# A change to a kernel

A Trainium2 kernel in Tile for eight cores. Each change is traced through the code before it is run; then its result is given, and at the end why.

## The inputs

From the reference program:

~~~python
kernel_name = 'mk_conv_preact_d2_conv_nhwc512_r2_6c1608'
~~~

The reference program's inputs, by name, type and shape, before any split over the cores:

~~~text
x: bfloat16 [8, 32, 32, 256]
L0_conv_qkv_w: bfloat16 [768, 256]
L0_conv_qkv_b: bfloat16 [768]
L0_conv_bias_table: bfloat16 [225, 16]
L1_conv_W: bfloat16 [256, 256]
L1_conv_b: bfloat16 [256]
~~~

## The kernel

This version passes the check below.

~~~python
import numpy as np
import ml_dtypes
from concourse import mybir
import concourse.bass as bass
from concourse.masks import make_identity
from concourse.replica_groups import get_cc_xor_peer_info
ALU = mybir.AluOpType
ACT = mybir.ActivationFunctionType
BF = mybir.dt.bfloat16
F32 = mybir.dt.float32
GROUP = [list(range(8))]
def input_shard_spec():
    return {"x": (None, "hbm", ("core_a", "core_b"), None)}
def _consts():
    sel = np.zeros((128, 128), np.float32)
    for j in range(64):
        for w in range(2):
            sel[(7 - j // 8) * 15 + 7 - j % 8, w * 64 + j] = 1.0
    gm = np.kron(np.eye(16), np.full((8, 8), 1.0 / 8192.0)).astype(np.float32)
    half = (np.arange(128) % 32 < 16).astype(np.float32)
    f = np.zeros((128, 132), np.float32)
    f[:, :128] = gm
    f[:, 128] = half
    f[:, 129] = 1.0 - half
    f[:, 130] = 1e-5
    mask = np.zeros((8, 128, 64), np.float32)
    for core in range(8):
        for w in range(2):
            wr, wc = 2 * (core % 2) + w, core // 2
            reg = np.zeros((8, 8))
            if wr == 3:
                reg[4:, :] += 2
            if wc == 3:
                reg[:, 4:] += 1
            reg = reg.reshape(64)
            mask[core, w * 64:(w + 1) * 64] = -100.0 * (reg[:, None] != reg[None, :])
    return sel.astype(ml_dtypes.bfloat16), f, mask.astype(ml_dtypes.bfloat16)
def kernel(tc, ins, outs):
    nc = tc.nc
    out = outs[0]
    x = ins["x"]
    qkv_w, qkv_b = ins["L0_conv_qkv_w"], ins["L0_conv_qkv_b"]
    btab, lw, lb = ins["L0_conv_bias_table"], ins["L1_conv_W"], ins["L1_conv_b"]
    sel_np, fc_np, mask_np = _consts()
    sel_d = nc.inline_tensor(sel_np, name="c_sel")
    fc_d = nc.inline_tensor(fc_np, name="c_f32")
    mask_d = nc.inline_tensor(mask_np, name="c_mask")
    units = [(t, 1) for t in range(8)]
    db = [nc.dram_tensor(f"db{u}", [n, 32, 32, 256], BF) for u, (_, n) in enumerate(units)]
    pid = nc.sync.partition_id()
    with (
        tc.sbuf_pool(name="const", bufs=1) as cp,
        tc.sbuf_pool(name="work", bufs=2) as wp,
        tc.psum_pool(name="spsum", bufs=1) as sp,
        tc.psum_pool(name="wpsum", bufs=4) as pp,
    ):
        nc.scalar.preload_act_table_set("natural_log_exp_and_others")
        xs = cp.tile([128, 8, 256], BF, name="xs")
        xr = x.rearrange("t r c d -> (r c) t d")
        nc.sync.dma_start(out=xs[:, 0:4, :], in_=xr[:, 0:4, :])
        nc.scalar.dma_start(out=xs[:, 4:8, :], in_=xr[:, 4:8, :])
        ones_t = cp.tile([128, 1], BF, name="ones_t")
        nc.gpsimd.memset(ones_t[:], 1.0)
        onesr = cp.tile([1, 128], BF, name="onesr")
        nc.gpsimd.memset(onesr[:], 1.0)
        ident = cp.tile([128, 128], BF, name="ident")
        make_identity(nc, ident[:])
        vx = [cp.tile([128, 2, 16, 17], BF, name=f"vx{i}") for i in range(2)]
        for v in vx:
            nc.gpsimd.memset(v[:, :, :, 16:17], 1.0)
        wraw = cp.tile([128, 6, 256], BF, name="wraw")
        nc.sync.dma_start(out=wraw[:], in_=qkv_w.rearrange("(a p) c -> p a c", p=128))
        fc = cp.tile([128, 132], F32, name="fc")
        nc.sync.dma_start(out=fc[:], in_=fc_d[:])
        sel = cp.tile([128, 128], BF, name="sel")
        nc.sync.dma_start(out=sel[:], in_=sel_d[:])
        mk = cp.tile([128, 64], BF, name="mk")
        nc.sync.dma_start(out=mk[:], in_=mask_d[bass.ds(pid, 1)].rearrange("a p f -> (a p) f"))
        qb = cp.tile([1, 256], BF, name="qb")
        nc.sync.dma_start(out=qb[:], in_=bass.AP(tensor=qkv_b[:].tensor, offset=0, ap=[[0, 1], [1, 256]]))
        vb = cp.tile([128, 256], BF, name="vb")
        lraw = cp.tile([128, 2, 256], BF, name="lraw")
        lbr = cp.tile([1, 256], BF, name="lbr")
        bg = cp.tile([113, 1024], BF, name="bg")
        gm, m_e, m_o, eps = fc[:, 0:128], fc[:, 128:129], fc[:, 129:130], fc[:, 130:131]
        x1 = [cp.tile([128, 2, 256], BF, name=f"x1_{p}") for p in range(4)]
        xT = [cp.tile([128, 8, 128], BF, name=f"xT{h}") for h in range(2)]
        wT = [cp.tile([128, 768], BF, name=f"wT{h}") for h in range(2)]
        lT = cp.tile([128, 2, 256], BF, name="lT")
        bm = cp.tile([128, 4, 4, 64], BF, name="bm")
        rz = cp.tile([128, 8, 16], F32, name="rz")
        qs = cp.tile([128, 2], F32, name="qs")
        qp = cp.tile([1, 256], BF, name="qp")
        gat1 = cp.tile([128, 8, 32], F32, name="gat1")
        gat2 = [cp.tile([128, 8, 8], F32, name=f"gat2_{p}") for p in range(4)]
        st = {}
        def bank(name, dt=F32):
            return pp.tile([128, 512 if dt == F32 else 1024], dt, name=name, tag="wk")
        def gs_reduce(key, gat, n):
            s = wp.tile([128, n], F32, name=f"s{n}")
            st["red", key] = nc.vector.tensor_reduce(out=s[:], in_=gat[:].rearrange("p r f -> p f r"), axis=mybir.AxisListType.X, op=ALU.add)
            st["s", key] = s
        def gs_mm(key, n):
            ps = bank("gs")
            nc.tensor.matmul(ps[:, 0:n], lhsT=gm, rhs=st["s", key][:], start=True, stop=True)
            st["gs", key] = ps
        def gs_var(key, n):
            n2, ps = n // 2, st["gs", key]
            m = wp.tile([128, n2], F32, name=f"m{n}")
            nc.vector.tensor_copy(m[:], ps[:, 0:n2])
            v = wp.tile([128, n2], F32, name=f"v{n}")
            nc.vector.tensor_tensor(out=v[:], in0=m[:], in1=m[:], op=ALU.mult)
            nc.vector.tensor_tensor(out=v[:], in0=ps[:, n2:n], in1=v[:], op=ALU.subtract)
            st["mv", key] = (m, v)
        def gs_rstd(key, n):
            m, v = st["mv", key]
            r = wp.tile([128, n // 2], F32, name=f"r{n}")
            nc.scalar.activation(out=v[:], in_=v[:], func=ACT.Ln, bias=eps)
            nc.scalar.activation(out=r[:], in_=v[:], func=ACT.Exp, scale=-0.5)
            st["r", key] = r
        def gs_shift(key, n):
            m, _ = st["mv", key]
            b = wp.tile([128, n // 2], F32, name=f"b{n}")
            nc.vector.scalar_tensor_tensor(out=b[:], in0=m[:], scalar=-1.0, in1=st["r", key][:], op0=ALU.mult, op1=ALU.mult)
            st["b", key] = b
        with tc.collective(
            replica_groups=GROUP,
            shared_outs=[d[:] for d in db] + [gat1[:]] + [g[:] for g in gat2],
            sems=13,
        ) as cc, tc.manual_schedule():
            sq = [cp.tile([128, n, 256], BF, name=f"sq{k}") for k, n in enumerate((4, 2, 2))]
            nc.vector.tensor_tensor(out=sq[0][:], in0=xs[:, 0:4, :], in1=xs[:, 0:4, :], op=ALU.mult)
            nc.vector.tensor_tensor(out=sq[1][:], in0=xs[:, 4:6, :], in1=xs[:, 4:6, :], op=ALU.mult)
            nc.scalar.activation(out=sq[2][:], in_=xs[:, 6:8, :], func=ACT.Square)
            stat1_ps = bank("stat1")
            xTp = [sp.tile([128, 1024], BF, name=f"xTp{h}", offset=2048 * h) for h in range(2)]
            wTp = [sp.tile([128, 1024], BF, name=f"wTp{h}", offset=4096 + 2048 * h) for h in range(2)]
            def stat1(s, k, t0, n, off):
                for t in range(t0, t0 + n):
                    for hf in range(2):
                        col = k * 16 + hf * 8 + t
                        nc.tensor.matmul(stat1_ps[:, col:col + 1], lhsT=s[:, t - off, hf * 128:(hf + 1) * 128], rhs=ones_t[:], start=True, stop=True)
            def xtr(hf, ts):
                for t in ts:
                    nc.tensor.transpose(xTp[hf][:, t * 128:(t + 1) * 128], xs[:, t, hf * 128:(hf + 1) * 128], ident[:])
            stat1(xs, 0, 0, 4, 0)
            xtr(0, range(4))
            stat1(sq[0], 1, 0, 4, 0)
            stat1(xs, 0, 4, 4, 0)
            stat1(sq[1], 1, 4, 2, 4)
            stat1(sq[2], 1, 6, 2, 6)
            st1 = cp.tile([128, 32], F32, name="st1")
            nc.vector.tensor_copy(st1[:], stat1_ps[:, 0:32])
            inc = cc.remote_dma_broadcast_einops(gat1[:], st1[:], remote_sem=cc.sems[0], repeat="R p f -> S p R f")
            cc.wait_inc(cc.sems[0], inc, acquire=[gat1[:]])
            bsrc = btab[:, :].tensor
            for lo, n in ((0, 112), (112, 1)):
                nc.gpsimd.dma_start(
                    out=bg[lo:lo + n, :].rearrange("p (a b) -> p a b", a=8),
                    in_=bass.AP(tensor=bsrc, offset=lo * 16, ap=[[16, n], [240, 8], [1, 128]]))
            nc.gpsimd.dma_start(out=vb[:], in_=bass.AP(tensor=qkv_b[:].tensor, offset=512, ap=[[0, 128], [1, 256]]))
            nc.gpsimd.dma_start(out=lraw[:], in_=lw.rearrange("(a p) c -> p a c", p=128))
            nc.gpsimd.dma_start(out=lbr[:], in_=bass.AP(tensor=lb[:].tensor, offset=0, ap=[[0, 1], [1, 256]]))
            def fill(n):
                ps = bank("fill")
                for _ in range(n):
                    nc.tensor.matmul(ps[:, 0:256], lhsT=ident[:], rhs=xs[:, 0, :], start=True, stop=True)
            def wtr(hf):
                for a in range(6):
                    c0 = (a // 2) * 256
                    if a < 4:
                        dst = wTp[hf][:, c0:c0 + 256].rearrange("p (tt g e) -> p g tt e", tt=2, g=4)[:, 2 * (a % 2):2 * (a % 2) + 2]
                        idn = ident[:].rearrange("p (g tt e) -> p g tt e", g=2, tt=2)
                    else:
                        dst = wTp[hf][:, a * 128:(a + 1) * 128]
                        idn = ident[:]
                    nc.tensor.transpose(dst, wraw[:, a, hf * 128:(hf + 1) * 128], idn)
            xtr(0, range(4, 8))
            nc.scalar.copy(xT[0][:], xTp[0][:].rearrange("p (t k) -> p t k", t=8))
            xtr(1, range(8))
            nc.vector.tensor_copy(xT[1][:], xTp[1][:].rearrange("p (t k) -> p t k", t=8))
            wtr(0)
            fill(4)
            nc.scalar.copy(wT[0][:, 256:768], wTp[0][:, 256:768])
            gs_reduce("g1", gat1, 32)
            gs_mm("g1", 32)
            gs_var("g1", 32)
            wtr(1)
            fill(6)
            gs_rstd("g1", 32)
            nc.vector.tensor_scalar(out=wT[0][:, 0:256], in0=wTp[0][:, 0:256], scalar1=0.25, scalar2=None, op0=ALU.mult)
            gs_shift("g1", 32)
            r1, b1 = st["r", "g1"], st["b", "g1"]
            def xn_stage(p, engs):
                xn = cp.tile([128, 2, 256], BF, name=f"xn{p}")
                st[p, "xn"] = xn
                for k, (hf, im) in enumerate(((0, 0), (1, 0), (0, 1), (1, 1))):
                    c = hf * 8 + 2 * p + im
                    o, i = xn[:, hf, im * 128:(im + 1) * 128], xT[hf][:, 2 * p + im, :]
                    if engs[k] == "A":
                        nc.scalar.activation(out=o, in_=i, func=ACT.Identity, scale=r1[:, c:c + 1], bias=b1[:, c:c + 1])
                    else:
                        e = nc.gpsimd if engs[k] == "P" else nc.vector
                        e.tensor_scalar(out=o, in0=i, scalar1=r1[:, c:c + 1], scalar2=b1[:, c:c + 1], op0=ALU.mult, op1=ALU.add)
            def proj(p, names="kq"):
                xn = st[p, "xn"]
                for nm in names:
                    base = 256 if nm == "k" else 0
                    dst = bank(nm)
                    st[p, nm + "ps"] = dst
                    for tt in range(2):
                        for hf in range(2):
                            w = wT[hf][:, base + tt * 128:base + (tt + 1) * 128]
                            nc.tensor.matmul(dst[:, tt * 256:(tt + 1) * 256], lhsT=w, rhs=xn[:, hf, :], start=(hf == 0), stop=(hf == 1))
            def proj_v(p):
                xn = st[p, "xn"]
                psv = bank("v")
                st[p, "vps"] = psv
                for im in range(2):
                    for hf in range(2):
                        nc.tensor.matmul(psv[:, im * 256:(im + 1) * 256], lhsT=xn[:, hf, im * 128:(im + 1) * 128], rhs=wT[hf][:, 512:768], start=(hf == 0), stop=(hf == 1))
            def evac_k(p):
                keo = wp.tile([128, 2, 512], BF, name="keo")
                st[p, "keo"] = keo
                for eo, m in enumerate((m_e, m_o)):
                    nc.scalar.activation(out=keo[:, eo, :], in_=st[p, "kps"][:], func=ACT.Copy, scale=m)
            def evac_q(p):
                q = wp.tile([128, 2, 256], BF, name="q")
                st[p, "q"] = q
                nc.vector.tensor_tensor(out=q[:], in0=st[p, "qps"][:].rearrange("p (a b) -> p a b", a=2), in1=qs[:, :, None].to_broadcast([128, 2, 256]), op=ALU.add)
            def evac_v(p):
                nc.vector.tensor_tensor(
                    out=vx[p % 2][:, :, :, 0:16], in0=st[p, "vps"][:].rearrange("p (a h d) -> p a h d", a=2, h=16),
                    in1=vb[:].rearrange("p (h d) -> p h d", h=16)[:, None].to_broadcast([128, 2, 16, 16]), op=ALU.add)
            def scores(p):
                sb = sp.tile([128, 4, 2, 4, 64], F32, name="sb", offset=0)
                st[p, "sb"] = sb
                keo, q = st[p, "keo"], st[p, "q"]
                for c in range(4):
                    for g in range(4):
                        nc.tensor.matmul(
                            sb[c * 32:(c + 1) * 32, g].rearrange("p a b c -> p a (b c)"), lhsT=ident[g * 32:(g + 1) * 32, g * 32:(g + 1) * 32],
                            rhs=bm[g * 32:(g + 1) * 32, c].rearrange("p h i -> p (h i)")[:, None, :].to_broadcast([32, 2, 256]),
                            start=True, stop=False, skip_group_check=True)
                for im in range(2):
                    for tt in range(2):
                        for eo in range(2):
                            for w in range(2):
                                for g in range(4):
                                    o = tt * 256 + im * 128 + w * 64
                                    nc.tensor.matmul(
                                        sb[w * 64:(w + 1) * 64, g, im, tt * 2 + eo, :],
                                        lhsT=keo[g * 32:(g + 1) * 32, eo, o:o + 64],
                                        rhs=q[g * 32:(g + 1) * 32, tt, im * 128 + w * 64:im * 128 + w * 64 + 64],
                                        start=False, stop=True, skip_group_check=True)
            def expo(p, im):
                at = wp.tile([128, 4, 4, 64], BF, name=f"at{im}")
                st[p, "at", im] = at
                nc.scalar.activation(out=at[:], in_=st[p, "sb"][:, :, im], func=ACT.Exp)
            def av_mm(p, ph):
                if ph == 0:
                    for im in range(2):
                        st[p, "av", im] = bank("av")
                for h in range(16):
                    for im in range(2):
                        w = ph ^ im
                        at = st[p, "at", im]
                        nc.tensor.matmul(
                            st[p, "av", im][w * 64:(w + 1) * 64, h * 17:h * 17 + 17],
                            lhsT=at[w * 64:(w + 1) * 64, h // 4, h % 4, :],
                            rhs=vx[p % 2][w * 64:(w + 1) * 64, im, h, :],
                            start=True, stop=True)
            def norm(p, im):
                t = 2 * p + im
                a3 = st[p, "av", im][:, 0:272].rearrange("p (h d) -> p h d", h=16)
                y = wp.tile([128, 256], BF, name="y")
                nc.vector.reciprocal(rz[:, t, :], a3[:, :, 16])
                nc.vector.tensor_tensor(out=y[:].rearrange("p (h d) -> p h d", h=16), in0=a3[:, :, 0:16], in1=rz[:, t, :, None].to_broadcast([128, 16, 16]), op=ALU.mult)
                nc.vector.tensor_tensor(out=x1[p][:, im, :], in0=y[:], in1=xs[:, t, :], op=ALU.add)
            def squares(p, eng):
                sq1 = wp.tile([128, 2, 256], BF, name="sq1")
                st[p, "sq1"] = sq1
                eng.tensor_tensor(out=sq1[:], in0=x1[p][:], in1=x1[p][:], op=ALU.mult)
            def stats2(p):
                ps = bank("st2p")
                for k, src in enumerate((x1[p], st[p, "sq1"])):
                    for im in range(2):
                        for hf in range(2):
                            c = k * 4 + hf * 2 + im
                            nc.tensor.matmul(ps[:, c:c + 1], lhsT=src[:, im, hf * 128:(hf + 1) * 128], rhs=ones_t[:], start=True, stop=True)
                st2 = wp.tile([128, 8], F32, name="st2")
                nc.vector.tensor_copy(st2[:], ps[:, 0:8])
                inc = cc.remote_dma_broadcast_einops(gat2[p][:], st2[:], remote_sem=cc.sems[1 + p], repeat="R p f -> S p R f")
                cc.wait_inc(cc.sems[1 + p], inc, acquire=[gat2[p][:]])
            def x1_tr(p):
                ps = bank("x1T", BF)
                st[p, "x1T"] = ps
                for im in range(2):
                    for hf in range(2):
                        j = hf * 2 + im
                        nc.tensor.transpose(ps[:, j * 128:(j + 1) * 128], x1[p][:, im, hf * 128:(hf + 1) * 128], ident[:])
            def x1_norm(p, im, engs):
                if im == 0:
                    st[p, "x1n"] = wp.tile([128, 2, 256], BF, name="x1n")
                x1n, r2, b2, x1T = st[p, "x1n"], st["r", p], st["b", p], st[p, "x1T"]
                for hf in range(2):
                    j = hf * 2 + im
                    o, i = x1n[:, hf, im * 128:(im + 1) * 128], x1T[:, j * 128:(j + 1) * 128]
                    if engs[hf] == "A":
                        nc.scalar.activation(out=o, in_=i, func=ACT.Identity, scale=r2[:, j:j + 1], bias=b2[:, j:j + 1])
                    else:
                        nc.vector.tensor_scalar(out=o, in0=i, scalar1=r2[:, j:j + 1], scalar2=b2[:, j:j + 1], op0=ALU.mult, op1=ALU.add)
            def linear(p, im):
                x1n = st[p, "x1n"]
                if im == 0:
                    st[p, "h"] = bank("h")
                h = st[p, "h"][:, im * 256:(im + 1) * 256]
                nc.tensor.matmul(h, lhsT=onesr[:], rhs=lbr[:], start=True, stop=False)
                for hf in range(2):
                    nc.tensor.matmul(h, lhsT=x1n[:, hf, im * 128:(im + 1) * 128], rhs=lT[:, hf, :], start=False, stop=(hf == 1))
            def send(unit, o):
                t0, n = units[unit]
                for arm in tc.SwitchCoreId(engines=[mybir.EngineType.Pool], n=128):
                    r = arm.logical % 8
                    pe = get_cc_xor_peer_info(arm.logical, r)
                    dst = db[unit][:, (r % 2) * 16:(r % 2) * 16 + 16, (r // 2) * 8:(r // 2) * 8 + 8, :].rearrange("n r c d -> r c n d")
                    cc.remote_dma(dst, o, remote_sem=cc.sems[5 + unit], pid=pe.peer_pid, routing_id=pe.peer_routing_id, dma_engine_mask=pe.peer_dma_mask)
                    if r == 0:
                        k = sum(bin(get_cc_xor_peer_info(arm.logical + k, k).peer_dma_mask).count("1") for k in range(8))
                        cc.wait_inc(cc.sems[5 + unit], k, acquire=[db[unit][:]])
            def store(t, after=None):
                d = nc.sync.dma_start(
                    out=out[t].rearrange("h w c -> (h w c)").rearrange("(a b) -> a b", a=64),
                    in_=db[t][0].rearrange("h w c -> (h w c)").rearrange("(a b) -> a b", a=64), cond=(pid == 0))
                if after is not None:
                    tc.add_manual_dep(
                        d.ins, after.ins.name, mybir.DependencyInfo(mybir.DependencyClass.Sync, mybir.DependencyReason.DATA),
                        reason="the statistics go ahead of the image")
            def lif(p, im):
                t = 2 * p + im
                h = st[p, "h"][:, im * 256:(im + 1) * 256]
                u = wp.tile([128, 256], F32, name=f"u{im}")
                st["u", t] = u
                if t == 0:
                    nc.vector.tensor_copy(u[:], h)
                else:
                    nc.vector.scalar_tensor_tensor(out=u[:], in0=st["v"][:], scalar=0.5, in1=h, op0=ALU.mult, op1=ALU.add)
                if t < 7:
                    v = wp.tile([128, 256], F32, name="vs")
                    nc.vector.scalar_tensor_tensor(out=v[:], in0=u[:], scalar=2.0, in1=u[:], op0=ALU.is_lt, op1=ALU.mult)
                    st["v"] = v
            def spike(p, im, eng):
                t = 2 * p + im
                u = st["u", t]
                o = wp.tile([128, 256], BF, name=f"o{im}")
                if eng is nc.gpsimd:
                    spk = wp.tile([128, 256], BF, name="spk")
                    eng.tensor_scalar(out=spk[:], in0=u[:], scalar1=2.0, scalar2=None, op0=ALU.is_ge)
                    eng.tensor_tensor(out=o[:], in0=spk[:], in1=x1[p][:, im, :], op=ALU.add)
                else:
                    eng.scalar_tensor_tensor(out=o[:], in0=u[:], scalar=2.0, in1=x1[p][:, im, :], op0=ALU.is_ge, op1=ALU.add)
                send(t, o[:])
            xn_stage(0, "ADDP")
            nc.scalar.copy(wT[1][:, 256:768], wTp[1][:, 256:768])
            nc.vector.tensor_scalar(out=wT[1][:, 0:256], in0=wTp[1][:, 0:256], scalar1=0.25, scalar2=None, op0=ALU.mult)
            for half in range(2):
                ps = bank("bsel")
                for cc_ in range(2):
                    c = half * 2 + cc_
                    for k in range(2):
                        for g in range(4):
                            o = ps[g * 32:(g + 1) * 32, cc_ * 256:(cc_ + 1) * 256]
                            if k == 0:
                                nc.tensor.matmul(o, lhsT=sel[0:113, c * 32:(c + 1) * 32], rhs=bg[:].rearrange("p (i g h) -> p i g h", g=4, h=4)[:, :, g, :], start=True, stop=False, skip_group_check=True)
                            else:
                                nc.tensor.matmul(o, lhsT=ident[:, c * 32:(c + 1) * 32], rhs=mk[:, :, None].to_broadcast([128, 64, 4]), start=False, stop=True, skip_group_check=True)
                o, i = bm[:, half * 2:half * 2 + 2].rearrange("p c h i -> p c i h"), ps[:].rearrange("p (c i h) -> p c i h", c=2, h=4)
                if half == 0:
                    nc.scalar.copy(o, i)
                else:
                    nc.vector.tensor_copy(o, i)
            nc.gpsimd.tensor_copy(qp[:].rearrange("p (tt g e) -> p g tt e", tt=2, g=4), qb[:].rearrange("p (g tt e) -> p g tt e", tt=2, g=4))
            for p in range(1, 4):
                xn_stage(p, "PPPP")
            proj(0)
            proj_v(0)
            ps = bank("qsp")
            for tt in range(2):
                nc.tensor.matmul(ps[:, tt:tt + 1], lhsT=qp[:, tt * 128:(tt + 1) * 128], rhs=onesr[:, 0:1], start=True, stop=True)
            nc.vector.tensor_scalar(out=qs[:], in0=ps[:, 0:2], scalar1=0.25, scalar2=None, op0=ALU.mult)
            evac_k(0)
            evac_q(0)
            evac_v(0)
            for i in range(4):
                a, b = i - 1, i - 2
                scores(i)
                expo(i, 0)
                expo(i, 1)
                if i < 3:
                    proj(i + 1, "k")
                    evac_k(i + 1)
                if a >= 0:
                    stats2(a)
                if i == 3:
                    spike(0, 1, nc.gpsimd)
                if i < 3:
                    proj(i + 1, "q")
                    evac_q(i + 1)
                if i < 3:
                    proj_v(i + 1)
                av_mm(i, 0)
                if a >= 0:
                    gs_reduce(a, gat2[a], 8)
                    gs_mm(a, 8)
                if a == 2:
                    store(0, st["red", 2])
                    store(1, st["red", 2])
                if i < 3:
                    evac_v(i + 1)
                if b >= 0:
                    linear(b, 0)
                    linear(b, 1)
                if i == 0:
                    ltp = bank("ltp", BF)
                    for hf in range(2):
                        for k in range(2):
                            nc.tensor.transpose(ltp[:, hf * 256 + k * 128:hf * 256 + (k + 1) * 128], lraw[:, k, hf * 128:(hf + 1) * 128], ident[:])
                    nc.vector.tensor_copy(lT[:], ltp[:, 0:512].rearrange("p (a b) -> p a b", a=2))
                if a >= 0:
                    gs_var(a, 8)
                    gs_rstd(a, 8)
                av_mm(i, 1)
                norm(i, 0)
                if a >= 0:
                    x1_tr(a)
                    gs_shift(a, 8)
                    x1_norm(a, 0, "AA")
                if b >= 0:
                    lif(b, 0)
                    spike(b, 0, nc.gpsimd)
                norm(i, 1)
                squares(i, nc.vector)
                if a >= 0:
                    x1_norm(a, 1, "DD")
                if b >= 0:
                    lif(b, 1)
            linear(2, 0)
            linear(2, 1)
            stats2(3)
            spike(1, 1, nc.gpsimd)
            lif(2, 0)
            spike(2, 0, nc.vector)
            x1_tr(3)
            gs_reduce(3, gat2[3], 8)
            for t in range(2, 4):
                store(t, st["red", 3])
            gs_mm(3, 8)
            gs_var(3, 8)
            gs_rstd(3, 8)
            lif(2, 1)
            gs_shift(3, 8)
            x1_norm(3, 0, "AD")
            linear(3, 0)
            x1_norm(3, 1, "AD")
            linear(3, 1)
            spike(2, 1, nc.vector)
            store(4)
            store(5)
            lif(3, 0)
            spike(3, 0, nc.vector)
            store(6)
            lif(3, 1)
            spike(3, 1, nc.vector)
            store(7)
~~~

## The check

Each version is built for the chip and then run in the instruction-level simulator with its race detector on. The run must end, and the outputs must be finite and agree with the reference within bounds. A version can fail by a data race, a semaphore race, a deadlock, NaN or inf, wrong values, a read of memory that it has not written, or a refusal by the build. The simulator fills memory that was never written with NaN and refuses most reads of bytes that still belong to an earlier tile. Tile gives a tile its slot at its first write; tiles of one tag take their slots in the order in which the code first writes them, while other ready work may be reordered; a deadlock over slots is found when the kernel is built. The race detector takes semaphore waits and drains, with what follows from them, as order. Queue order serves between TensorE's matmuls and transposes, except in the row-tile case below; on another engine it does not order a compute instruction's write after an earlier compute instruction's read, whatever the distance. It also counts as data races, when nothing orders them, two engines on one PSUM bank and 32-partition quadrant, reads included; two matmuls from different row tiles of one tiling mode into one bank and quadrant; and two Pool instructions in which different Q7 cores both read or both write the same 16 partitions, the cores being counted from each operand's start partition. A wait on an engine's compute instruction covers its earlier compute instructions. Most reads of SBUF or PSUM bytes last written under another tensor's name are refused, padding included.

## Change 1, to the kernel above

~~~diff
--- before.py
+++ after.py
@@ -52,7 +52,7 @@
         tc.sbuf_pool(name="const", bufs=1) as cp,
         tc.sbuf_pool(name="work", bufs=2) as wp,
         tc.psum_pool(name="spsum", bufs=1) as sp,
-        tc.psum_pool(name="wpsum", bufs=4) as pp,
+        tc.psum_pool(name="wpsum", bufs=1) as pp,
     ):
         nc.scalar.preload_act_table_set("natural_log_exp_and_others")
         xs = cp.tile([128, 8, 256], BF, name="xs")
@@ -83,6 +83,7 @@
         lbr = cp.tile([1, 256], BF, name="lbr")
         bg = cp.tile([113, 1024], BF, name="bg")
         gm, m_e, m_o, eps = fc[:, 0:128], fc[:, 128:129], fc[:, 129:130], fc[:, 130:131]
+        xv = [cp.tile([128, 2, 256], BF, name=f"xv{p}") for p in range(4)]
         x1 = [cp.tile([128, 2, 256], BF, name=f"x1_{p}") for p in range(4)]
         xT = [cp.tile([128, 8, 128], BF, name=f"xT{h}") for h in range(2)]
         wT = [cp.tile([128, 768], BF, name=f"wT{h}") for h in range(2)]
@@ -94,14 +95,19 @@
         gat1 = cp.tile([128, 8, 32], F32, name="gat1")
         gat2 = [cp.tile([128, 8, 8], F32, name=f"gat2_{p}") for p in range(4)]
         st = {}
-        def bank(name, dt=F32):
-            return pp.tile([128, 512 if dt == F32 else 1024], dt, name=name, tag="wk")
+        place = {"q": "X", "av0": "X", "stat1": "X", "st2p": "Y", "av1": "Y", "qsp": "Y", "gs": 1, "k": 0, "h": "Z", "x1T": "Z", "ltp": "Z", "bsel1": "Z"}
+        def bank(name, dt=F32, at=None):
+            at = place.get(name, "W") if at is None else at
+            shape = [128, 512 if dt == F32 else 1024]
+            if isinstance(at, int):
+                return sp.tile(shape, dt, name=f"{name}_{at}", offset=2048 * at)
+            return pp.tile(shape, dt, name=name, tag=at)
         def gs_reduce(key, gat, n):
             s = wp.tile([128, n], F32, name=f"s{n}")
             st["red", key] = nc.vector.tensor_reduce(out=s[:], in_=gat[:].rearrange("p r f -> p f r"), axis=mybir.AxisListType.X, op=ALU.add)
             st["s", key] = s
         def gs_mm(key, n):
-            ps = bank("gs")
+            ps = bank("gs", at="Y" if key == "g1" else None)
             nc.tensor.matmul(ps[:, 0:n], lhsT=gm, rhs=st["s", key][:], start=True, stop=True)
             st["gs", key] = ps
         def gs_var(key, n):
@@ -229,9 +235,9 @@
                 st[p, "q"] = q
                 nc.vector.tensor_tensor(out=q[:], in0=st[p, "qps"][:].rearrange("p (a b) -> p a b", a=2), in1=qs[:, :, None].to_broadcast([128, 2, 256]), op=ALU.add)
             def evac_v(p):
-                nc.vector.tensor_tensor(
-                    out=vx[p % 2][:, :, :, 0:16], in0=st[p, "vps"][:].rearrange("p (a h d) -> p a h d", a=2, h=16),
-                    in1=vb[:].rearrange("p (h d) -> p h d", h=16)[:, None].to_broadcast([128, 2, 16, 16]), op=ALU.add)
+                nc.scalar.copy(vx[p % 2][:, :, :, 0:16], st[p, "vps"][:].rearrange("p (a h d) -> p a h d", a=2, h=16))
+            def xv_stage(p):
+                nc.gpsimd.tensor_tensor(out=xv[p][:], in0=xs[:, 2 * p:2 * p + 2, :], in1=vb[:, None, :].to_broadcast([128, 2, 256]), op=ALU.add)
             def scores(p):
                 sb = sp.tile([128, 4, 2, 4, 64], F32, name="sb", offset=0)
                 st[p, "sb"] = sb
@@ -260,7 +266,7 @@
             def av_mm(p, ph):
                 if ph == 0:
                     for im in range(2):
-                        st[p, "av", im] = bank("av")
+                        st[p, "av", im] = bank(f"av{im}")
                 for h in range(16):
                     for im in range(2):
                         w = ph ^ im
@@ -270,13 +276,16 @@
                             lhsT=at[w * 64:(w + 1) * 64, h // 4, h % 4, :],
                             rhs=vx[p % 2][w * 64:(w + 1) * 64, im, h, :],
                             start=True, stop=True)
-            def norm(p, im):
-                t = 2 * p + im
-                a3 = st[p, "av", im][:, 0:272].rearrange("p (h d) -> p h d", h=16)
-                y = wp.tile([128, 256], BF, name="y")
-                nc.vector.reciprocal(rz[:, t, :], a3[:, :, 16])
-                nc.vector.tensor_tensor(out=y[:].rearrange("p (h d) -> p h d", h=16), in0=a3[:, :, 0:16], in1=rz[:, t, :, None].to_broadcast([128, 16, 16]), op=ALU.mult)
-                nc.vector.tensor_tensor(out=x1[p][:, im, :], in0=y[:], in1=xs[:, t, :], op=ALU.add)
+            def norm(p):
+                ims = range(2)
+                a3 = [st[p, "av", im][:, 0:272].rearrange("p (h d) -> p h d", h=16) for im in ims]
+                y = [wp.tile([128, 256], BF, name=f"y{im}") for im in ims]
+                for im in ims:
+                    nc.vector.reciprocal(rz[:, 2 * p + im, :], a3[im][:, :, 16])
+                for im in ims:
+                    nc.vector.tensor_tensor(out=y[im][:].rearrange("p (h d) -> p h d", h=16), in0=a3[im][:, :, 0:16], in1=rz[:, 2 * p + im, :, None].to_broadcast([128, 16, 16]), op=ALU.mult)
+                for im in ims:
+                    nc.vector.tensor_tensor(out=x1[p][:, im, :], in0=y[im][:], in1=xv[p][:, im, :], op=ALU.add)
             def squares(p, eng):
                 sq1 = wp.tile([128, 2, 256], BF, name="sq1")
                 st[p, "sq1"] = sq1
@@ -292,32 +301,33 @@
                 nc.vector.tensor_copy(st2[:], ps[:, 0:8])
                 inc = cc.remote_dma_broadcast_einops(gat2[p][:], st2[:], remote_sem=cc.sems[1 + p], repeat="R p f -> S p R f")
                 cc.wait_inc(cc.sems[1 + p], inc, acquire=[gat2[p][:]])
-            def x1_tr(p):
-                ps = bank("x1T", BF)
-                st[p, "x1T"] = ps
+            def x1_tr(p, split=False):
+                one = None if split else bank("x1T", BF)
                 for im in range(2):
+                    ps = bank("x1T", BF, at=2 * im) if split else one
+                    st[p, "x1T", im] = ps
                     for hf in range(2):
                         j = hf * 2 + im
                         nc.tensor.transpose(ps[:, j * 128:(j + 1) * 128], x1[p][:, im, hf * 128:(hf + 1) * 128], ident[:])
             def x1_norm(p, im, engs):
                 if im == 0:
-                    st[p, "x1n"] = wp.tile([128, 2, 256], BF, name="x1n")
-                x1n, r2, b2, x1T = st[p, "x1n"], st["r", p], st["b", p], st[p, "x1T"]
+                    st[p, "x1n"] = wp.tile([128, 2, 2, 128], BF, name="x1n")
+                x1n, r2, b2, x1T = st[p, "x1n"], st["r", p], st["b", p], st[p, "x1T", im]
                 for hf in range(2):
                     j = hf * 2 + im
-                    o, i = x1n[:, hf, im * 128:(im + 1) * 128], x1T[:, j * 128:(j + 1) * 128]
+                    o, i = x1n[:, im, hf, :], x1T[:, j * 128:(j + 1) * 128]
                     if engs[hf] == "A":
                         nc.scalar.activation(out=o, in_=i, func=ACT.Identity, scale=r2[:, j:j + 1], bias=b2[:, j:j + 1])
                     else:
                         nc.vector.tensor_scalar(out=o, in0=i, scalar1=r2[:, j:j + 1], scalar2=b2[:, j:j + 1], op0=ALU.mult, op1=ALU.add)
-            def linear(p, im):
-                x1n = st[p, "x1n"]
-                if im == 0:
-                    st[p, "h"] = bank("h")
-                h = st[p, "h"][:, im * 256:(im + 1) * 256]
+            def linear(p, im, split=False):
+                if im == 0 or split:
+                    st[p, "hps"] = bank("h", at=(3, "W")[im] if split else None)
+                h = st[p, "hps"][:, im * 256:(im + 1) * 256]
+                st[p, "h", im] = h
                 nc.tensor.matmul(h, lhsT=onesr[:], rhs=lbr[:], start=True, stop=False)
                 for hf in range(2):
-                    nc.tensor.matmul(h, lhsT=x1n[:, hf, im * 128:(im + 1) * 128], rhs=lT[:, hf, :], start=False, stop=(hf == 1))
+                    nc.tensor.matmul(h, lhsT=st[p, "x1n"][:, im, hf, :], rhs=lT[:, hf, :], start=False, stop=(hf == 1))
             def send(unit, o):
                 t0, n = units[unit]
                 for arm in tc.SwitchCoreId(engines=[mybir.EngineType.Pool], n=128):
@@ -338,7 +348,7 @@
                         reason="the statistics go ahead of the image")
             def lif(p, im):
                 t = 2 * p + im
-                h = st[p, "h"][:, im * 256:(im + 1) * 256]
+                h = st[p, "h", im]
                 u = wp.tile([128, 256], F32, name=f"u{im}")
                 st["u", t] = u
                 if t == 0:
@@ -364,7 +374,7 @@
             nc.scalar.copy(wT[1][:, 256:768], wTp[1][:, 256:768])
             nc.vector.tensor_scalar(out=wT[1][:, 0:256], in0=wTp[1][:, 0:256], scalar1=0.25, scalar2=None, op0=ALU.mult)
             for half in range(2):
-                ps = bank("bsel")
+                ps = bank(f"bsel{half}")
                 for cc_ in range(2):
                     c = half * 2 + cc_
                     for k in range(2):
@@ -382,6 +392,8 @@
             nc.gpsimd.tensor_copy(qp[:].rearrange("p (tt g e) -> p g tt e", tt=2, g=4), qb[:].rearrange("p (g tt e) -> p g tt e", tt=2, g=4))
             for p in range(1, 4):
                 xn_stage(p, "PPPP")
+                xv_stage(p - 1)
+            xv_stage(3)
             proj(0)
             proj_v(0)
             ps = bank("qsp")
@@ -397,76 +409,71 @@
                 expo(i, 0)
                 expo(i, 1)
                 if i < 3:
-                    proj(i + 1, "k")
-                    evac_k(i + 1)
+                    proj_v(i + 1)
+                    evac_v(i + 1)
+                    proj(i + 1, "q")
+                    evac_q(i + 1)
                 if a >= 0:
                     stats2(a)
-                if i == 3:
-                    spike(0, 1, nc.gpsimd)
-                if i < 3:
-                    proj(i + 1, "q")
-                    evac_q(i + 1)
-                if i < 3:
-                    proj_v(i + 1)
-                av_mm(i, 0)
-                if a >= 0:
-                    gs_reduce(a, gat2[a], 8)
-                    gs_mm(a, 8)
-                if a == 2:
-                    store(0, st["red", 2])
-                    store(1, st["red", 2])
-                if i < 3:
-                    evac_v(i + 1)
                 if b >= 0:
                     linear(b, 0)
                     linear(b, 1)
+                    lif(b, 0)
+                    spike(b, 0, nc.gpsimd)
                 if i == 0:
                     ltp = bank("ltp", BF)
                     for hf in range(2):
                         for k in range(2):
                             nc.tensor.transpose(ltp[:, hf * 256 + k * 128:hf * 256 + (k + 1) * 128], lraw[:, k, hf * 128:(hf + 1) * 128], ident[:])
                     nc.vector.tensor_copy(lT[:], ltp[:, 0:512].rearrange("p (a b) -> p a b", a=2))
+                av_mm(i, 0)
+                if i < 3:
+                    proj(i + 1, "k")
+                    evac_k(i + 1)
+                if a >= 0:
+                    gs_reduce(a, gat2[a], 8)
+                    gs_mm(a, 8)
+                    if a == 2:
+                        store(0, st["red", 2])
+                        store(1, st["red", 2])
+                if b >= 0:
+                    lif(b, 1)
+                    spike(b, 1, nc.gpsimd)
                 if a >= 0:
                     gs_var(a, 8)
                     gs_rstd(a, 8)
                 av_mm(i, 1)
-                norm(i, 0)
                 if a >= 0:
                     x1_tr(a)
                     gs_shift(a, 8)
                     x1_norm(a, 0, "AA")
-                if b >= 0:
-                    lif(b, 0)
-                    spike(b, 0, nc.gpsimd)
-                norm(i, 1)
+                    if i == 3:
+                        x1_norm(a, 1, "AA")
+                norm(i)
                 squares(i, nc.vector)
-                if a >= 0:
+                if 0 <= a < 2:
                     x1_norm(a, 1, "DD")
-                if b >= 0:
-                    lif(b, 1)
             linear(2, 0)
             linear(2, 1)
             stats2(3)
-            spike(1, 1, nc.gpsimd)
             lif(2, 0)
             spike(2, 0, nc.vector)
-            x1_tr(3)
+            x1_tr(3, split=True)
             gs_reduce(3, gat2[3], 8)
-            for t in range(2, 4):
+            for t in range(2, 5):
                 store(t, st["red", 3])
             gs_mm(3, 8)
             gs_var(3, 8)
             gs_rstd(3, 8)
             lif(2, 1)
             gs_shift(3, 8)
-            x1_norm(3, 0, "AD")
-            linear(3, 0)
-            x1_norm(3, 1, "AD")
-            linear(3, 1)
-            spike(2, 1, nc.vector)
-            store(4)
+            x1_norm(3, 0, "AA")
+            linear(3, 0, split=True)
+            x1_norm(3, 1, "DD")
+            linear(3, 1, split=True)
+            lif(3, 0)
+            spike(2, 1, nc.gpsimd)
             store(5)
-            lif(3, 0)
             spike(3, 0, nc.vector)
             store(6)
             lif(3, 1)
~~~

### Trace

1. The hunks, in order.
 - `wpsum` goes from `bufs=4` (one tag) to `bufs=1`.
 - Four tiles `xv0..3`, [128,2,256] BF, are new.
 - `place`/`bank` map names to tags X, Y, Z, W in `wpsum`, or to an integer bank of `spsum`. `gs_mm` uses "Y" for g1, else bank 1.
 - `evac_v` becomes a ScalarE copy without bias. `xv_stage` adds `vb` to `xs` on GpSimd.
 - `av_mm` names its tiles `av0`/`av1`. `norm(p)` handles both images with tiles y0 and y1 and adds `xv`.
 - `x1_tr` gets `split` (banks 0 and 2). `x1n` becomes [128,2,2,128]. `linear` gets `split` (bank 3, tag W). `lif` reads `st[p,"h",im]`.
 - `bsel0`/`bsel1` go to W and Z, and `xv_stage` calls are added.
 - The main loop and tail are reordered; `store(4)` joins the loop that waits on reduction 3.

2. PSUM space. `spsum` reaches offset 2048*3+2048 = 8192 bytes, 4 banks. `wpsum` has four tags X, Y, Z, W with one 2 KiB slot each, 4 banks. The total is 8, and the Trainium skill's page on PSUM gives 8 banks of 2 KiB per partition. It fits exactly. `at=0` is handled by `is None`, so bank 0 is not mistaken for a default.

3. Tag X with one slot: can a tile be needed before its predecessor's last reader?
 - stat1, read by the copy to `st1`, precedes q(0).
 - q(0) is read by `evac_q(0)` before the loop.
 - Trip 0: q(1), `evac_q(1)`, then `av_mm(0,0)` writes av0. `av_mm(0,1)` completes it and `norm(0)` reads it.
 - Trip 1: q(2) comes after `norm(0)`. Trip 3 has only av0.
 Every reader stands before the next first write, so X has no cycle.

4. Tag Y. gs for g1 is read by `gs_var("g1")`, and qsp by the `qs` scaling. Trip 0: av1, read by `norm(0)`. Trip 1: `stats2(0)` writes st2p and its copy reads it, then av1. After trip 3, `stats2(3)` follows `norm(3)`. No overlap.

5. Tag Z. bsel1 is evacuated by VectorE; ltp in trip 0 is copied to `lT`.
 - Trip 1: x1T(0), last read by `x1_norm(0,1,"DD")` at the end.
 - Trip 2: `linear(0,*)` writes h, read by `lif(0,0)` and `lif(0,1)`; `x1_tr(1)` comes after both.
 - Trip 3: h(1) is read by both `lif` calls, then x1T(2) by two "AA" calls.
 - Tail: h(2) is read by `lif(2,0)` and `lif(2,1)`. `x1_tr(3, split=True)` stands between those two, but takes banks 0 and 2, not Z.
 The cycle that step would otherwise have made is absent.

6. Tag W. Two fills are unread, then bsel0 with its ScalarE copy. v(0) to v(3) are each evacuated by `evac_v` directly after or before the next v, and h(3,1) comes last. Good.

7. Integer banks against `sb`, which covers banks 0..3 (4*2*4*64*4 = 8192 bytes).
 - k(0) in bank 0 follows the read of `xTp[0]` and precedes `scores(0)` through `evac_k(0)`.
 - Trip 0: `expo(0,0)` and `expo(0,1)` read sb, later k(1) writes bank 0 and `evac_k(1)` reads it. Trip 1's `scores(1)` follows.
 - Trip 1: gs(0) writes bank 1 and `gs_var(0)` reads it before `scores(2)`.
 - Tail: x1T in banks 0 and 2, gs(3) in bank 1, h(3,0) in bank 3, all after `expo(3,1)`; gs(2) was read in trip 3.
 Could several small tiles placed over one large tile lose the wait on sb's readers? `sb` over `xTp` and `wTp` shows that tiles at overlapping offsets are handled in the other direction; the printed code shows nothing that separates the two, so a small doubt stays.

8. Bank conflicts between engines. In the tail ScalarE reads bank 0 for `x1_norm(3,0,"AA")` and VectorE bank 2 for "DD": separate banks and separate tiles. In the loop "AA" and "DD" read one Z tile; two engines on one tensor's bank are serialised by Tile. `lif(3,0)` reads bank 3 while `linear(3,1)` writes W. No unordered pair.

9. Row tiles. `av_mm` still writes partitions 0-63 from rows 0-63 and 64-127 from rows 64-127, with `w = ph ^ im`, now in X and Y. In one bank the two phases touch different quadrants. k in bank 0 comes between two sb tiles, with `expo` and `evac_k` reads on either side; these order it against the 32-row tiles.

10. Arithmetic of the bias. Formerly out = sum(a(v+b))/sum(a) = sum(a v)/sum(a) + b, as column 16 of `vx` is one. Now `y` omits b and `xv = xs + vb` restores it. Channel order: `vb` was read as (h d), that is h*16+d, the same order as `y` and the 256 columns of `xs`. `xv[p][:, im]` takes `xs[:, 2*p+im]`, the former t. The bf16 rounding of `xv` is one extra rounding in place of that of v plus bias; a spike near 2.0 could flip, as it could before. This is no structural error.

11. Writers of `xv` and legality. `xv_stage(0..2)` run in the p loop and `xv_stage(3)` after it, all before the first `norm`. Operands are SBUF and start at partition 0, so each Q7 core keeps its own 16 partitions, and GpSimd touches no PSUM. `vb` has its DMA earlier. `evac_v` reads PSUM on ScalarE and writes bf16 to SBUF, with three free dims: legal. Column 16 keeps its memset.

12. `vx[(i+1)%2]` is now written before `av_mm(i,0)`. Its last readers are `av_mm(i-1,*)`, earlier in the code, and Tile tracks the write after those reads; `av_mm(i,*)` uses the other tile. It closes.

13. `x1n` indices: written at `[:, im, hf, :]` from column block j = hf*2+im, read as `x1n[:, im, hf, :]` against `lT[:, hf, :]`. Under split, im 0 writes blocks 0 and 2 in bank 0 and im 1 blocks 1 and 3 in bank 2; reads use the same j. `h` for im 1 lies at columns 256:512 of W, and those are written. No unwritten byte is read.

14. LIF order. Trip 2 runs t=0,1, trip 3 t=2,3, then 4, 5, 6, 7; `st["v"]` passes in that order. `spike(2,1)` after `lif(3,0)` reads `u1` of t=5, whose slot survives until two u1 tiles later. `spike(b,1)` follows its `lif(b,1)`. Good.

15. Semaphores and sends. Indices remain 0, 1..4 and 5..12, 13 in all, each with one expected total. Each `store(t)` follows `spike` of t: `store(0)`/`store(1)` in trip 3 after trip 2's sends, and `store(4)` after `spike(2,0)`. The manual edge from reduction 3 points forward, and every core has issued `stats2(3)` before it. No wait cycle between cores appears.

16. SBUF growth is 4 KiB for `xv` and about 1 KiB for y1, far from the limit. The v8, r8 and s8 tiles have two slots, and only one iteration's set lives at a time.

17. Weighing: no step found a fault. The riskiest access is `bank("k")` and the other small tiles over `sb`'s banks; it closes by `expo(i, 1)` before them and `evac_k`/`gs_var` before the next `scores`. The remaining risk is how Tile tracks partly overlapping offsets, and the rounding near the spike threshold. The forecast is that the version passes.

Verdict before the run: it passes the check (chance of passing: 83 in 100).

### Result

The version passed the check.

## Why change 1 passed

A near version deadlocked:

~~~text
concourse.bass_interp.DeadlockException: Deadlock detected!
Tile gs_1_1998 (needed by I-1999, InstMatmult from kernel.py::111) is waiting for a slot of tag 'offset=2048 bytes=2048 bufs=1 align_bytes=32' of pool 'spsum' (bufs=1); all of that tag's slots are held by x1T_1_1990.
If the tiles on a line above must be live at the same time, raise bufs= for their tag or give some of them another tag.
If tiles on the same bytes must be live at the same time, give one of them other bytes, for example with offset= or a larger ring window.
Core 0, ins I-2001, InstTensorCopy from kernel.py::116 deadlocked waiting for instruction I-1999, InstMatmult from kernel.py::111 to complete in instruction I-2001
[cut]
~~~

From that version to this one:

~~~diff
--- before.py
+++ after.py
@@ -305,5 +305,5 @@
                 one = None if split else bank("x1T", BF)
                 for im in range(2):
-                    ps = bank("x1T", BF, at=im) if split else one
+                    ps = bank("x1T", BF, at=2 * im) if split else one
                     st[p, "x1T", im] = ps
                     for hf in range(2):
@@ -323,5 +323,5 @@
             def linear(p, im, split=False):
                 if im == 0 or split:
-                    st[p, "hps"] = bank("h", at=2 + im if split else None)
+                    st[p, "hps"] = bank("h", at=(3, "W")[im] if split else None)
                 h = st[p, "hps"][:, im * 256:(im + 1) * 256]
                 st[p, "h", im] = h
~~~

The place most likely to break is the tail, where `x1_tr(3, split=True)` is written before `gs_mm(3, 8)`. A transposed tile there keeps its bytes until its `x1_norm`. `x1_norm(3, 1, "DD")` needs scale and shift from `gs_var`, `gs_rstd` and `gs_shift`, which all start from the `gs` tile. `place` puts `gs` at bank 1 of `spsum`, so no tile of `x1_tr(3)` may take bank 1. `at=2 * im` gives banks 0 and 2.

The near version had `at=im`, so the second tile was `x1T_1`. Its message names that pair: `gs_1_1998` waits for the slot at offset 2048, held by `x1T_1_1990`, and the `InstTensorCopy` waits for the matmul. That copy is the first instruction of `gs_var`, and the holder's release depends on it. The deciding rule comes from the message: a tile placed at an offset waits for the tile holding those bytes. The build found the cycle, so no program existed.

The other hunk takes `h` of image 0 to bank 3, since bank 2 now holds the second transposed tile; `h` of image 1 goes to tag W, whose `v` tiles are already read. The new `x1T` placement with the old `h` placement was not run. Before change 1, `gs` and `x1T` shared a tag with `bufs=4`, so each could hold its own slot.

On a chip. No chip run of this version is shown, and a pass in the simulator leaves that open.

The trace in hindsight. The forecast was right. Step 7 decided it, with "x1T in banks 0 and 2, gs(3) in bank 1, h(3,0) in bank 3": disjoint banks. It did not follow the dependence from `gs` to `x1_norm(3, 1, "DD")`, so it never said why bank 1 had to stay free, and step 17 ranked the tiles over `sb` as the main risk.

Step 10 is false in "one extra rounding in place of that of v plus bias": `evac_v` still rounds v to bf16 in `vx`, so the rounding of `xv` is additional. The pass settles that doubt for the check's bounds, and the doubt in step 7 about small tiles over `sb`, which rested on unseen builder behaviour.

To carry over. When PSUM tiles get fixed banks in place of a rotating tag, list for each bank the tile held at every write, and check that its last reader does not depend on the tile waiting for that bank.
